# A change to a kernel

A Trainium2 kernel in raw Bass. Each change is traced through the code before it is run; then its result is given, and at the end why.

## The inputs

From the reference program:

~~~python
kernel_name = 'mk_adj_resnorm_d4_adj_r2_e2d566'
~~~

The reference program's inputs, by name, type and shape:

~~~text
x: float32 [4096, 128]
adj: float32 [4096, 4096]
L0_gnn_W_in: float32 [128, 128]
L0_gnn_W_out: float32 [128, 128]
L1_gnn_t: float32 [1]
L1_gnn_alpha: float32 [1]
L1_gnn_W: float32 [128, 128]
L1_gnn_b: float32 [128]
L2_gnn_W0: float32 [3, 128, 128]
L2_gnn_b0: float32 [128]
L2_gnn_W1: float32 [3, 128, 128]
L2_gnn_b1: float32 [128]
L3_gnn_beta1: float32 [1]
L3_gnn_beta2: float32 [1]
~~~

## The kernel

This version passes the check below. Parts that the changes do not touch are left out, as marked.

~~~python
import concourse.bass as bass
from concourse import mybir
from contextlib import ExitStack
def build_gnn_stack(nc, x, adj, w_in, w_out, alpha, w1t, b1, w2a, b2a, w2b, b2b, beta1, beta2, out):
    fp32 = mybir.dt.float32
    fp32r = mybir.dt.float32r
    ALU = mybir.AluOpType
    ACT = mybir.ActivationFunctionType
    AX = mybir.AxisListType
    P = 128
    N, D = x.shape
    NT = N // P
    Q = 32
    NA = P // Q
    RANGE = N // NA
    CH = 512
    NCH = N // CH
    TPC = CH // P
    GR = CH // Q
    NQ = 4
    QC = RANGE // NQ
    NU = 2 * NQ
    SETS = QC // Q // 2
    FR = 4
    TR = 4
    OC = N // 2
    OT = 2
    NO = NT // OT
    EPS = 1e-5
    NEG = -1e9
    LEAK = 0.3
    NORM_MIN2 = 1e-24
    KINDS = ["in", "l1", "cheb1", "cheb2", "cheb1", "cheb2f"]
    AGG_DVE = [1, 3, 5]
    X_PASSES = [0, 1, 3, 5]
    LN_PASSES = [0, 1, 5]
    ELU_PASSES = [3, 5]
    FOLD_PASSES = [0, 1, 2, 3, 4]
    def nth(passes, p, k):
        return NCH * passes.index(p) + k
    ctx = ExitStack()
    with ctx:
        def sb(name, shape, dt=fp32):
            return ctx.enter_context(nc.sbuf_tensor(name, shape, dt))
        def sem(name):
            return ctx.enter_context(nc.semaphore(name))
        sc = sb("sc", [P, 3])
        ident = sb("ident", [P, P])
# ... lines 49 to 56 left out
        with ExitStack() as passes_ctx:
            def sb_a(name, shape, dt=fp32):
                return passes_ctx.enter_context(nc.sbuf_tensor(name, shape, dt))
# ... lines 60 to 84 left out
        PT2 = 2 * P
        pt_h = sb("pt_h", [P, NT, PT2], fp32r)
        pt_l = sb("pt_l", [P, NT, PT2], fp32r)
        k_h = sb("k_h", [P, N], fp32r)
        k_l = sb("k_l", [P, N], fp32r)
        v_h = sb("v_h", [P, NT, D], fp32r)
        v_l = sb("v_l", [P, NT, D], fp32r)
        o_s = sb("o_s", [P, PT2])
# ... lines 93 to 95 left out
        hk = sb("hk", [P, PT2])
# ... lines 97 to 104 left out
        x3_d = nc.dram_tensor("x3_d", [N, D], fp32, kind="Internal").ap()
        h_d = nc.dram_tensor("h_d", [N, D], fp32, kind="Internal").ap()
        hk_d = nc.dram_tensor("hk_d", [P, N], fp32, kind="Internal").ap()
        psum = ctx.enter_context(nc.psum_tensor("psum", [P, 8, CH], fp32))
# ... lines 109 to 148 left out
        max_ready = sem("max_ready")
        exp_done = sem("exp_done")
        tp_done = sem("tp_done")
        ev_high = sem("ev_high")
        ev_low = sem("ev_low")
        k_high = sem("k_high")
        k_split = sem("k_split")
        v_high = sem("v_high")
        v_split = sem("v_split")
        q_raw = sem("q_raw")
        q_made = sem("q_made")
        qh_ready = sem("qh_ready")
        ql_ready = sem("ql_ready")
        pv_done = sem("pv_done")
        o_staged = sem("o_staged")
        ot_ready = sem("ot_ready")
        h_done = sem("h_done")
        h_ready = sem("h_ready")
        hs_ready = sem("hs_ready")
        hss_ready = sem("hss_ready")
# ... lines 169 to 172 left out
        hx_ready = sem("hx_ready")
        hk_ready = sem("hk_ready")
        hk_stored = sem("hk_stored")
        hk_free = sem("hk_free")
        x3_stored = sem("x3_stored")
# ... lines 178 to 182 left out
        def pairs(eng, body):
            body(0, 0)
            body(1, 1)
            with eng.Fori(1, NCH // 2) as m:
                body(m * 2, 0)
                body(m * 2 + 1, 1)
        def before(passes, p, k):
            whole = NCH * len([q for q in passes if q < p])
            return whole + k if p in passes else whole
        def wait_apart(eng, semaphore, value):
            eng.wait_ge(semaphore, value)
            eng.sem_inc(carried, 1)
        def wait_some(eng, semaphore, value):
            if not (isinstance(value, int) and value <= 0):
                eng.wait_ge(semaphore, value)
        def attention(eng, step):
            for tt in range(4):
                step(0, tt, True, tt >= 2, False)
            with eng.Fori(1, NT // 4 - 1) as g:
                for tt in range(4):
                    step(g, tt, True, True, tt % 2 == 0)
            for tt in range(4):
                step(NT // 4 - 1, tt, True, True, tt % 2 == 0)
            step(NT // 4, 0, False, True, True)
            step(NT // 4, 1, False, True, False)
            step(NT // 4, 2, False, False, True)
        def next_tile(g, tt):
            return (g, tt + 1) if tt < 3 else (g + 1, 0)
        def pt_cut(w, tt):
            return (slice(None), slice(4 * w, 4 * w + 4), slice(tt % 2 * P, (tt % 2 + 1) * P))
        def row(ap):
            return ap.rearrange("p a d -> p (a d)")
        class Steps:
            def __init__(self, eng, semaphore, base):
                self.eng, self.semaphore, self.base, self.n = eng, semaphore, base, 0
            def inc(self, instruction):
                instruction.then_inc(self.semaphore, 1)
                self.n += 1
            def wait(self):
                self.eng.wait_ge(self.semaphore, self.base + self.n)
        block = ctx.enter_context(nc.Block())
        @block.sync
        def _(sp):
            for sweep in range(2):
                for n in range(NO):
# ... lines 228 to 230 left out
                    src = adj[n * OT * P:(n + 1) * OT * P, sweep * OC:(sweep + 1) * OC]
                    sp.dma_start(ring[:, n % FR, :].rearrange("p (t c) -> p t c", t=OT),
                                 src.rearrange("(t p) c -> p t c", p=P)).then_inc(loaded[n % FR], 16)
            sp.wait_ge(o_pe, 2 * NO + FR)
            sp.wait_ge(o_act, OT * (2 * NO + FR))
            sp.wait_ge(o_dve, 2 * NO + FR)
            for p in range(6):
                with sp.Fori(0, NCH) as k:
                    for h in range(NQ):
                        wait_apart(sp, transposed, k * (2 * NQ) + (2 * NQ * NCH * p + 2 * h + 2))
                        for a in range(NA):
# ... lines 242 to 244 left out
                            sp.dma_start(dst, src.rearrange("(g q) c -> q g c", q=Q)).then_inc(loaded[h], 16)
            sp.wait_ge(transposed, 2 * NQ * NCH * 6 + 2 * FR)
            for layer in range(2):
                if layer == 1:
                    sp.wait_ge(pv_done, NT // 2)
                    sp.wait_ge(hk_stored, 16 * (NT // 2))
                    sp.dma_start(xt[:, :], hk_d).then_inc(h_loaded[0], 16)
                    sp.wait_ge(h_stored, 16 * (NT // 2))
                    sp.dma_start(xn[:, :, :], h_d.rearrange("(t p) d -> p t d", p=P)).then_inc(h_loaded[1], 16)
                with sp.Fori(0, NT // 4) as g:
                    for tt in range(4):
                        wait_apart(sp, tp_done, g * 32 + (8 * NT * layer + 8 * tt + 8))
                        sp.dma_start(ring[:, tt, :], adj[bass.ds(g * 4 * P + tt * P, P), :])\
                          .then_inc(loaded[tt], 16)
        N_CONSTS = 11
        LOADS_O = 2 * NO // FR * 16
        LOADS_P = LOADS_O + 6 * NCH * NA * 16
        @block.tensor
        def _(pe):
            pe.sem_inc(o_pe, FR)
            pe.sem_inc(mm_done, TR)
            pe.sem_inc(y_ready, 1)
# ... lines 267 to 272 left out
            with pe.Fori(0, 2) as sweep:
                pe.wait_ge(o_res, sweep + 1)
                for n in range(NO):
                    pe.wait_ge(loaded[n % FR], sweep * (LOADS_O // 2) + 16 * (n // FR + 1))
                    tile = ring[:, n % FR, :].rearrange("p (t c) -> p t c", t=OT)
                    for t in range(OT):
# ... lines 279 to 292 left out
            for p in range(6):
# ... lines 294 to 296 left out
                def multiply(k, parity, u):
                    pe.wait_ge(transposed, NU * NCH * p + k * NU + u + 1 + 2 * FR)
                    for s in range(SETS):
                        b = u * SETS + s
                        last = nc.tensor.matmul(psum[:, parity, :], xf[:, p % 2, b, :], tring[:, u % TR, s, :],
                                                start=(b == 0), stop=(b == NT - 1))
                    last.then_inc(mm_done, 1)
                def rows(k):
# ... lines 305 to 308 left out
                    for t in range(TPC):
                        o = psum[:, 2, t * D:(t + 1) * D]
                        cut = slice(t * P, (t + 1) * P)
                        if kind == "in":
                            last = nc.tensor.matmul(o, agg_s[:, cut], w_in_s[:, :], start=True, stop=True)
                        elif kind == "l1":
                            last = nc.tensor.matmul(o, agg_s[:, cut], w1_s[:, :], start=True, stop=True)
                        elif kind == "cheb1":
                            last = nc.tensor.transpose(o, agg_s[:, cut], ident[:, :])
                        else:
                            w = w2_s[:, (p - 3) // 2]
                            nc.tensor.matmul(o, st0[:, cut], w[:, 0, :], start=True, stop=False)
                            nc.tensor.matmul(o, st1[:, cut], w[:, 1, :], start=False, stop=False)
                            last = nc.tensor.matmul(o, agg_s[:, cut], w[:, 2, :], start=False, stop=True)
                    last.then_inc(y_ready, 1)
                def columns(k):
                    if p not in X_PASSES:
                        return
                    src = ys
                    if p == 5:
                        src = ns
                        pe.wait_ge(ns_ready, k + 1)
                    else:
                        pe.wait_ge(ys_ready, NCH * p + k + 1)
                    pe.wait_ge(xt_done, before(X_PASSES, p, k) + 1)
                    for t in range(TPC):
                        last = nc.tensor.transpose(psum[:, 3, t * P:(t + 1) * P], src[:, t, :], ident[:, :])
                    last.then_inc(x_ready, 1)
                def chunk(k, parity):
                    first = isinstance(k, int) and k == 0
                    for u in range(NU):
                        multiply(k, parity, u)
                        if u == 1 and not first:
                            rows(k - 1)
                    if not first:
                        columns(k - 1)
                pairs(pe, chunk)
                rows(NCH - 1)
                columns(NCH - 1)
            for layer in range(2):
                R0 = NT * layer
                G0 = NT // 2 * layer
                pe.wait_ge(k_split, 4 * (layer + 1))
                def step(g, tt, scores, back, pending):
                    if scores:
                        pe.wait_ge(ql_ready, g * 4 + (R0 + tt + 1))
                    for q in range(4):
                        if scores:
                            pe.wait_ge(s_masked, g * 16 + (4 * (R0 + tt) + q + 1))
                            slot = tt % 2
                            for weights, parts in ((q_h, (k_h, k_l)), (q_l, (k_h,))):
                                for c in range(2):
                                    j = (2 * q + c) * CH
                                    for part in parts:
                                        last = nc.tensor.matmul(psum[:, 2 * (q % 2) + c, :], weights[:, slot, :],
                                                                part[:, j:j + CH],
                                                                start=(weights is q_h and part is k_h),
                                                                stop=(weights is q_l), skip_group_check=True)
                            last.then_inc(s_ready, 1)
                        if q == 0 and pending:
                            G = g * 2 + (tt // 2 - 2)
                            pe.wait_ge(o_staged, G + (G0 + 1))
                            if layer == 0:
                                pe.wait_ge(hk_ready, G + 1)
                            else:
                                pe.wait_ge(h_ready, G + G0)
                            for t in range(2):
                                last = nc.tensor.transpose(psum[:, 7, t * P:(t + 1) * P],
                                                           o_s[:, t * P:(t + 1) * P], ident[:, :])
                            last.then_inc(ot_ready, 1)
                        if back:
                            if q == 0:
                                pe.wait_ge(exp_done, g * 4 + (R0 + tt - 1))
                            for w in (2 * q, 2 * q + 1):
                                pe.wait_ge(ev_low, g * 32 + (8 * (R0 + tt - 2) + w + 1))
                                for i in range(4):
                                    u = 4 * w + i
                                    last = nc.tensor.transpose(psum[:, 4 + w % 2, i * P:(i + 1) * P],
                                                               ring[:, (tt - 2) % 4, u * P:(u + 1) * P], ident[:, :])
                                last.then_inc(tp_done, 1)
                    if pending and layer == 0:
                        pe.wait_ge(hns_ready, g * 2 + (tt // 2 - 1))
                        for t in range(2):
                            last = nc.tensor.transpose(psum[:, 7, PT2 + t * P:PT2 + (t + 1) * P],
                                                       hz[:, t, :], ident[:, :])
                        last.then_inc(hx_ready, 1)
                    if back and tt % 2:
                        pe.wait_ge(ev_low, g * 32 + (8 * (R0 + tt - 1) + 2))
                        pe.wait_ge(v_split, 2 * (layer + 1))
                        for u in range(NT):
                            for v, probs in ((v_h, pt_h), (v_h, pt_l), (v_l, pt_h)):
                                last = nc.tensor.matmul(psum[:, 6, 0:PT2], v[:, u, :], probs[:, u, :],
                                                        start=(u == 0 and v is v_h and probs is pt_h),
                                                        stop=(u == NT - 1 and v is v_l))
                        last.then_inc(pv_done, 1)
                attention(pe, step)
        SWEEP_STEPS = NO * OT + 4
        POST_STEPS = {"in": 2, "l1": 3, "cheb1": 0, "cheb2": 1, "cheb2f": 6}
        H_STEPS = (2, 5)
        @block.vector
        def _(ve):
            ve.sem_inc(o_dve, FR)
            ve.sem_inc(o_res, 1)
            ve.sem_inc(transposed, 2 * FR)
            ve.sem_inc(y_used, 1)
            ve.sem_inc(s_masked, 2)
            ve.sem_inc(ev_low, 2)
            ve.wait_ge(x_in, 16 * (1 + NA))
            ve.wait_ge(consts, 16 * N_CONSTS)
            deg_c = psum[:, 4, 0:NT // 2]
            with ve.Fori(0, 2) as sweep:
                steps = Steps(ve, dve_step, sweep * SWEEP_STEPS)
                acc = psum[:, 4:8, :].rearrange("p b c -> p (b c)")
                for n in range(NO):
                    ve.wait_ge(loaded[n % FR], sweep * (LOADS_O // 2) + 16 * (n // FR + 1))
                    tile = ring[:, n % FR, :].rearrange("p (t c) -> p t c", t=OT)
                    for t in range(OT):
                        if n + t == 0:
                            ins = nc.vector.tensor_copy(acc, tile[:, t, :])
                        else:
                            steps.wait()
                            ins = nc.vector.tensor_tensor(acc, acc, tile[:, t, :], ALU.add)
# ... lines 431 to 450 left out
            steps = Steps(ve, dve_step, 2 * SWEEP_STEPS)
            ve.wait_ge(o_act, OT * (2 * NO + FR))
            ve.wait_ge(o_res, 3)
            deg = rowp[:, 0, :]
# ... lines 455 to 477 left out
            def moments(steps, src, tiles):
                for t in range(tiles):
                    last = nc.vector.bn_stats(stats[:, t, :], src[:, t, :])
                steps.inc(last)
                wait_apart(ve, steps.semaphore, steps.base + steps.n)
                for t in range(tiles):
                    last = nc.vector.bn_aggr(mv[:, t, :], stats[:, t, :])
                steps.inc(last)
                steps.wait()
                nc.vector.tensor_scalar(var_s[:, 0:tiles], mv[:, 0:tiles, 1], EPS, None, ALU.add).then_inc(var_ready, 1)
# ... lines 488 to 490 left out
                def transpose(k, u):
                    if u % 2 == 0:
                        ve.wait_ge(loaded[u // 2], LOADS_O + 16 * NA * (NCH * p + 1) + k * (16 * NA))
                    ve.wait_ge(mm_done, NU * NCH * p + k * NU + u + 1)
                    src = ring[:, u // 2, :].rearrange("p (g b q) -> p g b q", g=GR, q=Q)
                    src = src[:, :, u % 2 * SETS:(u % 2 + 1) * SETS, :]
                    dst = tring[:, u % TR].rearrange("p b (g q) -> p g b q", q=Q)
                    nc.vector.transpose(dst, src).then_inc(transposed, 1)
# ... lines 499 to 513 left out
                def ys_free(k):
                    wait_some(ve, xn_copied, before(LN_PASSES, p, k))
                    wait_some(ve, folded, before(FOLD_PASSES, p, k) * (16 * NA))
                    wait_some(ve, x_ready, before(X_PASSES, p, k))
                    if p == 5:
                        wait_some(ve, x3_stored, k * 16)
                def layernorm(k, p_index, src):
                    ve.wait_ge(rstd_ready, k + (p_index + 1))
                    for t in range(TPC):
                        last = nc.vector.tensor_scalar(ys[:, t, :], src[:, t, :], mv[:, t, 0:1], rstd[:, t:t + 1],
                                                       ALU.subtract, ALU.mult)
                    last.then_inc(ys_ready, 1)
# ... lines 526 to 609 left out
                def chunk(k, parity):
                    first = isinstance(k, int) and k == 0
                    for u in range(NU):
                        transpose(k, u)
                        if u == 1 and not first:
                            aggregate(k - 1, 1 - parity)
                        if 3 <= u <= 6 and not first:
                            epilogue(k - 1, u - 3)
# ... lines 618 to 626 left out
            for layer in range(2):
                R0 = NT * layer
                G0 = NT // 2 * layer
                def mask(g, tt):
                    ve.wait_ge(loaded[tt], LOADS_P + 16 * (NT // 4 * layer + 1) + g * 16)
                    nc.vector.tensor_scalar(ring[:, tt, :], ring[:, tt, :], 0.0, NEG, ALU.is_le, ALU.mult)\
                      .then_inc(masked, 1)
                def query_low(g, tt):
                    ve.wait_ge(qh_ready, g * 4 + (R0 + tt + 1))
                    nc.vector.tensor_tensor(q_l[:, tt % 2, :], q_f[:, 1, :], q_h[:, tt % 2, :].bitcast(fp32),
                                            ALU.subtract).then_inc(ql_ready, 1)
                def values_low(part):
                    ve.wait_ge(v_high, 2 * layer + part + 1)
                    half = slice(part * (NT // 2), (part + 1) * (NT // 2))
                    nc.vector.tensor_tensor(v_l[:, half, :], xn[:, half, :], v_h[:, half, :].bitcast(fp32),
                                            ALU.subtract).then_inc(v_split, 1)
                def finish(g, tt):
                    G = g * 2 + (tt // 2 - 2)
                    steps = Steps(ve, h_done, G * H_STEPS[layer] + h_base)
                    ve.wait_ge(ot_ready, G + (G0 + 2))
                    steps.inc(nc.vector.reciprocal(rsum[:, :], esum[:, bass.ds(G * 2, 2)]))
                    steps.wait()
                    for t in range(2):
                        last = nc.vector.tensor_scalar(hr[:, t, :], psum[:, 7, t * D:(t + 1) * D],
                                                       rsum[:, t:t + 1], None, ALU.mult)
                    last.then_inc(h_ready, 1)
                    ve.wait_ge(h_ready, G + (G0 + 1))
                    if layer == 0:
                        ve.wait_ge(hy_free, G + 1)
                        nc.vector.scalar_tensor_tensor(hy[:, :, :], hr[:, :, :], LEAK, hr[:, :, :],
                                                       ALU.mult, ALU.max).then_inc(hs_ready, 1)
                        ve.wait_ge(hs_ready, G + 1)
                        for t in range(2):
                            last = nc.vector.tensor_tensor_reduce(out=hr[:, t, :], in0=hy[:, t, :], in1=hy[:, t, :],
                                                                  scale=1.0, scalar=0.0, op0=ALU.mult, op1=ALU.add,
                                                                  accum_out=ss[:, t:t + 1])
                        steps.inc(last)
                        steps.wait()
                        nc.vector.tensor_scalar(ss[:, 0:2], ss[:, 0:2], NORM_MIN2, None, ALU.max)\
                          .then_inc(hss_ready, 1)
                        ve.wait_ge(hrn_ready, G + 1)
                        for t in range(2):
                            last = nc.vector.tensor_scalar(hz[:, t, :], hy[:, t, :], rn[:, t:t + 1], None, ALU.mult)
                        last.then_inc(hns_ready, 1)
                    else:
                        steps.inc(nc.vector.scalar_tensor_tensor(hy[:, :, :], hr[:, :, :], LEAK, hr[:, :, :],
                                                                 ALU.mult, ALU.max))
                        steps.wait()
                        ve.wait_ge(x3_loaded, G * 16 + 16)
                        steps.inc(nc.vector.tensor_tensor(hy[:, :, :], hy[:, :, :], x3_s[:, :, :], ALU.add))
                        steps.wait()
                        moments(steps, hy, 2)
                        ve.wait_ge(rstd_ready, G + (3 * NCH + 1))
                        ve.wait_ge(out_free, G + 1)
                        for t in range(2):
                            last = nc.vector.tensor_scalar(hz[:, t, :], hy[:, t, :], mv[:, t, 0:1], rstd[:, t:t + 1],
                                                           ALU.subtract, ALU.mult)
                        last.then_inc(out_ready, 1)
                    assert steps.n == H_STEPS[layer], steps.n
                def step(g, tt, scores, back, pending):
                    last_tile = isinstance(g, int) and g * 4 + tt == NT - 1
                    if scores:
                        ve.wait_ge(masked, g * 4 + (R0 + tt + 1))
                    for q in range(4):
                        if scores:
                            wait_apart(ve, s_ready, g * 16 + (4 * (R0 + tt) + q + 1))
                            b = 2 * (q % 2)
                            part = ring[:, tt, q * 2 * CH:(q + 1) * 2 * CH]
                            nc.vector.tensor_tensor_reduce(
                                out=part, in0=psum[:, b:b + 2, :].rearrange("p b c -> p (b c)"), in1=part,
                                scale=1.0, scalar=-3e38, op0=ALU.add, op1=ALU.max,
                                accum_out=mx[:, tt % 2, q:q + 1]).then_inc(s_masked, 1)
                        if back:
                            for w in (2 * q, 2 * q + 1):
                                ve.wait_ge(ev_high, g * 32 + (8 * (R0 + tt - 2) + w + 1))
                                cut = pt_cut(w, tt)
                                nc.vector.tensor_tensor(pt_l[cut], psum[:, 4 + w % 2, :].rearrange(
                                    "p (u i) -> p u i", i=P), pt_h[cut].bitcast(fp32), ALU.subtract)\
                                  .then_inc(ev_low, 1)
                        if q == 0 and scores and not last_tile:
                            query_low(*next_tile(g, tt))
                        if pending and q == 1:
                            finish(g, tt)
                    if scores:
                        ve.wait_ge(s_masked, g * 16 + (4 * (R0 + tt) + 6))
                        nc.vector.tensor_reduce(out=nmx[:, tt:tt + 1], in_=mx[:, tt % 2, :], axis=AX.X, op=ALU.max,
                                                negate=True).then_inc(max_ready, 1)
                        if not last_tile:
                            mask(*next_tile(g, tt))
                    if isinstance(g, int) and g == 0 and tt < 2:
                        values_low(tt)
                for part in range(4):
                    cut = slice(part * (N // 4), (part + 1) * (N // 4))
                    ve.wait_ge(k_high, 4 * layer + part + 1)
                    nc.vector.tensor_tensor(k_l[:, cut], xt[:, cut], k_h[:, cut].bitcast(fp32), ALU.subtract)\
                      .then_inc(k_split, 1)
                query_low(0, 0)
                mask(0, 0)
                attention(ve, step)
                h_base += NT // 2 * H_STEPS[layer]
        @block.scalar
        def _(act):
            act.sem_inc(o_act, OT * FR)
            act.sem_inc(xt_done, 1)
            act.sem_inc(hk_ready, 1)
            act.dma_start(xn[:, :, :], x.rearrange("(t p) d -> p t d", p=P)).then_inc(x_in, 16)
            for a in range(NA):
# ... lines 734 to 746 left out
            with act.Fori(0, 2) as sweep:
                for n in range(NO):
                    act.wait_ge(loaded[n % FR], sweep * (LOADS_O // 2) + 16 * (n // FR + 1))
                    tile = ring[:, n % FR, :].rearrange("p (t c) -> p t c", t=OT)
                    for t in range(OT):
                        act.wait_ge(o_act, sweep * (OT * NO) + (OT * (FR + n) + t))
                        nc.scalar.activation(junk, tile[:, t, :], ACT.Copy,
                                             accum_out=rowp[:, bass.ds(sweep, 1), n * OT + t:n * OT + t + 1]
                                             .rearrange("p a b -> p (a b)")).then_inc(o_act, 1)
                act.wait_ge(o_mm, sweep + 1)
                act.wait_ge(o_pe, sweep * NO + (NO + FR))
                nc.scalar.activation(out_s, psum[:, 0:4, :].rearrange("p b c -> p (b c)"), ACT.Copy)\
                  .then_inc(o_copied, 1)
                act.wait_ge(o_dve, sweep * NO + (NO + FR))
                nc.scalar.activation(col_s, psum[:, 4:8, :].rearrange("p b c -> p (b c)"), ACT.Copy)\
                  .then_inc(o_copied, 1)
            act.wait_ge(consts, 16 * N_CONSTS)
            for p in range(6):
                kind = KINDS[p]
                def stage(k, parity):
                    cut = bass.ds(k * CH, CH)
                    act.wait_ge(y_ready, k + (NCH * p + 1))
                    if kind in ("cheb2", "cheb2f"):
                        act.wait_ge(xt_done, before(X_PASSES, p, 0) + 1)
                        nc.scalar.activation(st0[:, :], xt[:, cut], ACT.Copy)
                        act.wait_ge(agg_act, NCH * p)
                        nc.scalar.activation(st1[:, :], t1t[:, cut], ACT.Copy).then_inc(agg_act, 1)
                        return
                    act.wait_ge(mm_done, k * NU + (NU * (NCH * p + 1) + TR))
# ... lines 776 to 778 left out
                    elif kind == "in":
                        nc.scalar.activation(agg_s[:, :], psum[:, parity, :], ACT.Copy).then_inc(agg_act, 1)
                    else:
                        wait_some(act, agg_act, NCH * p)
                        nc.scalar.activation(t1t[:, cut], psum[:, parity, :], ACT.Copy)
                        nc.scalar.activation(agg_s[:, :], psum[:, parity, :], ACT.Copy).then_inc(agg_act, 1)
                def elu(k):
                    if p in ELU_PASSES:
                        act.wait_ge(elu_in, k + (before(ELU_PASSES, p, 0) + 1))
                        nc.scalar.activation(ns[:, :, :], ns[:, :, :], ACT.Exp).then_inc(elu_out, 1)
                def columns(k):
                    if p in X_PASSES:
                        wait_apart(act, x_ready, k + (before(X_PASSES, p, 0) + 1))
                        nc.scalar.activation(xt[:, bass.ds(k * CH, CH)], psum[:, 3, :], ACT.Copy).then_inc(xt_done, 1)
                def chunk(k, parity):
                    stage(k, parity)
                    if not (isinstance(k, int) and k == 0):
                        columns(k - 1)
                    elu(k)
# ... lines 798 to 800 left out
            act.wait_ge(xn_copied, 3 * NCH)
            for layer in range(2):
                R0 = NT * layer
                G0 = NT // 2 * layer
                if layer == 1:
                    act.wait_ge(h_loaded[0], 16)
                for part in range(4):
                    cut = slice(part * (N // 4), (part + 1) * (N // 4))
                    nc.scalar.activation(k_h[:, cut], xt[:, cut], ACT.Copy).then_inc(k_high, 1)
                def query_high(g, tt):
                    act.wait_ge(q_made, g * 4 + (R0 + tt + 1))
                    nc.scalar.activation(q_h[:, tt % 2, :], q_f[:, 1, :], ACT.Copy).then_inc(qh_ready, 1)
                def step(g, tt, scores, back, pending):
                    last_tile = isinstance(g, int) and g * 4 + tt == NT - 1
                    G = g * 2 + (tt // 2 - 2)
                    if scores and not last_tile:
                        query_high(*next_tile(g, tt))
                    if pending:
                        act.wait_ge(pv_done, G + (G0 + 1))
                        act.wait_ge(ot_ready, G + (G0 + 1))
                        nc.scalar.activation(o_s[:, :], psum[:, 6, 0:PT2], ACT.Copy).then_inc(o_staged, 1)
                    if back:
                        if isinstance(g, int) and g == 0 and tt == 2:
                            act.wait_ge(v_split, 2 * (layer + 1))
                        for w in range(8):
                            act.wait_ge(tp_done, g * 32 + (8 * (R0 + tt - 2) + w + 1 + 8 * FR))
                            nc.scalar.activation(pt_h[pt_cut(w, tt)], psum[:, 4 + w % 2, :].rearrange(
                                "p (u i) -> p u i", i=P), ACT.Copy).then_inc(ev_high, 1)
                    if pending and layer == 0:
                        act.wait_ge(hk_free, G + 1)
                        act.wait_ge(hx_ready, G + 1)
                        nc.scalar.activation(hk[:, :], psum[:, 7, PT2:2 * PT2], ACT.Copy).then_inc(hk_ready, 1)
                    if scores:
                        act.wait_ge(max_ready, g * 4 + (R0 + tt + 1))
                        nc.scalar.activation(ring[:, tt, :], ring[:, tt, :], ACT.Exp, bias=nmx[:, tt:tt + 1],
                                             accum_out=esum[:, bass.ds(g * 4 + tt, 1)]).then_inc(exp_done, 1)
                query_high(0, 0)
                if layer == 1:
                    act.wait_ge(h_loaded[1], 16)
                for part in range(2):
                    half = slice(part * (NT // 2), (part + 1) * (NT // 2))
                    nc.scalar.activation(v_h[:, half, :], xn[:, half, :], ACT.Copy).then_inc(v_high, 1)
                attention(act, step)
        @block.gpsimd
        def _(pool):
            nc.gpsimd.memset(ones[:, :], 1.0).then_inc(ident_ready, 1)
            nc.gpsimd.memset(mhalf[:, :], -0.5).then_inc(ident_ready, 1)
            nc.gpsimd.memset(ident[:, :], 0.0).then_inc(ident_ready, 1)
            pool.wait_ge(ident_ready, 3)
            nc.gpsimd.affine_select(out=ident[:, :], in_=ident[:, :], compare_op=ALU.not_equal, fill=1.0,
                                    base=0, pattern=[[-1, P]], channel_multiplier=1).then_inc(ident_ready, 1)
            pool.sem_inc(hy_free, 1)
# ... lines 853 to 877 left out
            for layer in range(2):
                R0 = NT * layer
                def query(g, tt):
                    if not (layer == 0 and isinstance(g, int) and g * 4 + tt == 0):
                        pool.wait_ge(ql_ready, g * 4 + (R0 + tt))
                    cut = bass.ds(g * (4 * P) + tt * P, P)
                    nc.gpsimd.tensor_tensor(q_f[:, 0, :], k_h[:, cut].bitcast(fp32), k_l[:, cut].bitcast(fp32),
                                            ALU.add).then_inc(q_raw, 1)
                    wait_apart(pool, q_raw, g * 4 + (R0 + tt + 1))
                    nc.gpsimd.tensor_scalar(q_f[:, 1, :], q_f[:, 0, :], sc[:, 1 + layer:2 + layer], None, ALU.mult)\
                      .then_inc(q_made, 1)
                def x3_rows(G):
                    return bass.ds(G * PT2, PT2)
                def step(g, tt, scores, back, pending):
                    G = g * 2 + (tt // 2 - 2)
                    if scores and not (isinstance(g, int) and g * 4 + tt == NT - 1):
                        query(*next_tile(g, tt))
                    if pending and layer == 0:
                        wait_apart(pool, hs_ready, G + 1)
                        pool.dma_start(h_d[x3_rows(G), :].rearrange("(t p) d -> p t d", p=P), hy[:, :, :])\
                          .then_inc(h_stored, 16)
                        pool.wait_ge(hss_ready, G + 1)
                        nc.gpsimd.tensor_tensor(rn[:, 0:2], ss[:, 0:2], mhalf[:, 0:2], ALU.pow).then_inc(hrn_ready, 1)
                        pool.wait_ge(h_stored, G * 16 + 16)
                        pool.sem_inc(hy_free, 1)
                        wait_apart(pool, hk_ready, G + 2)
                        pool.dma_start(hk_d[:, x3_rows(G)], hk[:, :]).then_inc(hk_stored, 16)
                        pool.wait_ge(hk_stored, G * 16 + 16)
                        pool.sem_inc(hk_free, 1)
                    if pending and layer == 1:
                        pool.wait_ge(var_ready, G + (3 * NCH + 1))
                        nc.gpsimd.tensor_tensor(rstd[:, 0:2], var_s[:, 0:2], mhalf[:, 0:2], ALU.pow)\
                          .then_inc(rstd_ready, 1)
                        wait_apart(pool, out_ready, G + 1)
                        pool.dma_start(out[x3_rows(G), :].rearrange("(t p) d -> p t d", p=P), hz[:, :, :])\
                          .then_inc(out_done, 16)
                        if not (isinstance(g, int) and g * 2 + tt // 2 - 2 == NT // 2 - 1):
                            pool.dma_start(x3_s[:, :, :], x3_d[x3_rows(G + 1), :].rearrange("(t p) d -> p t d", p=P))\
                              .then_inc(x3_loaded, 16)
                        pool.wait_ge(out_done, G * 16 + 16)
                        pool.sem_inc(out_free, 1)
                pool.wait_ge(k_split, 4 * (layer + 1))
                if layer == 1:
                    pool.sem_inc(out_free, 1)
                    pool.dma_start(x3_s[:, :, :], x3_d[0:PT2, :].rearrange("(t p) d -> p t d", p=P))\
                      .then_inc(x3_loaded, 16)
                query(0, 0)
                attention(pool, step)
            pool.wait_ge(out_done, 16 * (NT // 2))
    return nc
_INS = ["x", "adj", "L0_gnn_W_in", "L0_gnn_W_out", "L1_gnn_alpha", "L1_gnn_W", "L1_gnn_b",
        "L2_gnn_W0", "L2_gnn_b0", "L2_gnn_W1", "L2_gnn_b1", "L3_gnn_beta1", "L3_gnn_beta2"]
def kernel(**inputs):
# ... lines 931 to 933 left out
    from concourse.bass_utils import run_bass_kernel_spmd
    nc = bacc.Bacc("TRN2", target_bir_lowering=False, num_devices=1)
    arrays, args = {}, []
    for name in _INS:
# ... lines 938 to 942 left out
        args.append(nc.dram_tensor(f"in_{name}_dram", a.shape, mybir.dt.from_np(a.dtype),
                                   kind="ExternalInput").ap())
    out = nc.dram_tensor("out_dram", (4096, 128), mybir.dt.float32, kind="ExternalOutput").ap()
# ... lines 946 to 949 left out
~~~

## The check

Each version is built for the chip and then run in the instruction-level simulator with its race detector on. The run must end, and the outputs must be finite and agree with the reference within bounds. A version can fail by a data race, a semaphore race, a deadlock, NaN or inf, wrong values, a read of memory that it has not written, or a refusal by the build. The simulator fills memory that was never written with NaN and refuses most reads of bytes that still belong to an earlier tile.

## Change 1, to the kernel above

~~~diff
--- before.py
+++ after.py
@@ -200,12 +200,11 @@
                 step(0, tt, True, tt >= 2, False)
             with eng.Fori(1, NT // 4 - 1) as g:
                 for tt in range(4):
-                    step(g, tt, True, True, tt % 2 == 0)
+                    step(g, tt, True, True, True)
             for tt in range(4):
-                step(NT // 4 - 1, tt, True, True, tt % 2 == 0)
-            step(NT // 4, 0, False, True, True)
-            step(NT // 4, 1, False, True, False)
-            step(NT // 4, 2, False, False, True)
+                step(NT // 4 - 1, tt, True, True, True)
+            for tt in range(4):
+                step(NT // 4, tt, False, tt < 2, True)
         def next_tile(g, tt):
             return (g, tt + 1) if tt < 3 else (g + 1, 0)
         def pt_cut(w, tt):
@@ -349,7 +348,15 @@
                 R0 = NT * layer
                 G0 = NT // 2 * layer
                 pe.wait_ge(k_split, 4 * (layer + 1))
-                def step(g, tt, scores, back, pending):
+                def product(block, last_of_all=False):
+                    for u in range(4 * block, 4 * block + 4):
+                        for v, probs in ((v_h, pt_h), (v_h, pt_l), (v_l, pt_h)):
+                            last = nc.tensor.matmul(psum[:, 6, 0:PT2], v[:, u, :], probs[:, u, :],
+                                                    start=(u == 0 and v is v_h and probs is pt_h),
+                                                    stop=(u == NT - 1 and v is v_l))
+                    if last_of_all:
+                        last.then_inc(pv_done, 1)
+                def step(g, tt, scores, back, ends):
                     if scores:
                         pe.wait_ge(ql_ready, g * 4 + (R0 + tt + 1))
                     for q in range(4):
@@ -365,42 +372,41 @@
                                                                 start=(weights is q_h and part is k_h),
                                                                 stop=(weights is q_l), skip_group_check=True)
                             last.then_inc(s_ready, 1)
-                        if q == 0 and pending:
-                            G = g * 2 + (tt // 2 - 2)
-                            pe.wait_ge(o_staged, G + (G0 + 1))
-                            if layer == 0:
-                                pe.wait_ge(hk_ready, G + 1)
-                            else:
-                                pe.wait_ge(h_ready, G + G0)
-                            for t in range(2):
-                                last = nc.tensor.transpose(psum[:, 7, t * P:(t + 1) * P],
-                                                           o_s[:, t * P:(t + 1) * P], ident[:, :])
-                            last.then_inc(ot_ready, 1)
-                        if back:
-                            if q == 0:
-                                pe.wait_ge(exp_done, g * 4 + (R0 + tt - 1))
-                            for w in (2 * q, 2 * q + 1):
+                        if back and q == 0:
+                            pe.wait_ge(exp_done, g * 4 + (R0 + tt - 1))
+                        for w in (2 * q, 2 * q + 1):
+                            if ends and tt % 2 == 0 and w < 4:
+                                pe.wait_ge(ev_low, g * 32 + (8 * (R0 + tt - 3) + w + 4 + 1 + 2))
+                                product(w + 4, last_of_all=(w == 3))
+                            if back:
                                 pe.wait_ge(ev_low, g * 32 + (8 * (R0 + tt - 2) + w + 1))
                                 for i in range(4):
                                     u = 4 * w + i
                                     last = nc.tensor.transpose(psum[:, 4 + w % 2, i * P:(i + 1) * P],
                                                                ring[:, (tt - 2) % 4, u * P:(u + 1) * P], ident[:, :])
                                 last.then_inc(tp_done, 1)
-                    if pending and layer == 0:
+                            if back and tt % 2 and w >= 4:
+                                if w == 4:
+                                    pe.wait_ge(v_split, 2 * (layer + 1))
+                                pe.wait_ge(ev_low, g * 32 + (8 * (R0 + tt - 2) + w - 4 + 1 + 2))
+                                product(w - 4)
+                    if ends and tt % 2 == 0:
+                        G = g * 2 + (tt // 2 - 2)
+                        pe.wait_ge(o_staged, G + (G0 + 1))
+                        if layer == 0:
+                            pe.wait_ge(hk_ready, G + 1)
+                        else:
+                            pe.wait_ge(h_ready, G + G0)
+                        for t in range(2):
+                            last = nc.tensor.transpose(psum[:, 7, t * P:(t + 1) * P],
+                                                       o_s[:, t * P:(t + 1) * P], ident[:, :])
+                        last.then_inc(ot_ready, 1)
+                    if ends and tt % 2 and layer == 0:
                         pe.wait_ge(hns_ready, g * 2 + (tt // 2 - 1))
                         for t in range(2):
                             last = nc.tensor.transpose(psum[:, 7, PT2 + t * P:PT2 + (t + 1) * P],
                                                        hz[:, t, :], ident[:, :])
                         last.then_inc(hx_ready, 1)
-                    if back and tt % 2:
-                        pe.wait_ge(ev_low, g * 32 + (8 * (R0 + tt - 1) + 2))
-                        pe.wait_ge(v_split, 2 * (layer + 1))
-                        for u in range(NT):
-                            for v, probs in ((v_h, pt_h), (v_h, pt_l), (v_l, pt_h)):
-                                last = nc.tensor.matmul(psum[:, 6, 0:PT2], v[:, u, :], probs[:, u, :],
-                                                        start=(u == 0 and v is v_h and probs is pt_h),
-                                                        stop=(u == NT - 1 and v is v_l))
-                        last.then_inc(pv_done, 1)
                 attention(pe, step)
         SWEEP_STEPS = NO * OT + 4
         POST_STEPS = {"in": 2, "l1": 3, "cheb1": 0, "cheb2": 1, "cheb2f": 6}
@@ -683,7 +689,7 @@
                                                            ALU.subtract, ALU.mult)
                         last.then_inc(out_ready, 1)
                     assert steps.n == H_STEPS[layer], steps.n
-                def step(g, tt, scores, back, pending):
+                def step(g, tt, scores, back, ends):
                     last_tile = isinstance(g, int) and g * 4 + tt == NT - 1
                     if scores:
                         ve.wait_ge(masked, g * 4 + (R0 + tt + 1))
@@ -703,15 +709,14 @@
                                 nc.vector.tensor_tensor(pt_l[cut], psum[:, 4 + w % 2, :].rearrange(
                                     "p (u i) -> p u i", i=P), pt_h[cut].bitcast(fp32), ALU.subtract)\
                                   .then_inc(ev_low, 1)
-                        if q == 0 and scores and not last_tile:
-                            query_low(*next_tile(g, tt))
-                        if pending and q == 1:
+                        if ends and tt % 2 and q == 1:
                             finish(g, tt)
                     if scores:
                         ve.wait_ge(s_masked, g * 16 + (4 * (R0 + tt) + 6))
                         nc.vector.tensor_reduce(out=nmx[:, tt:tt + 1], in_=mx[:, tt % 2, :], axis=AX.X, op=ALU.max,
                                                 negate=True).then_inc(max_ready, 1)
                         if not last_tile:
+                            query_low(*next_tile(g, tt))
                             mask(*next_tile(g, tt))
                     if isinstance(g, int) and g == 0 and tt < 2:
                         values_low(tt)
@@ -810,23 +815,24 @@
                 def query_high(g, tt):
                     act.wait_ge(q_made, g * 4 + (R0 + tt + 1))
                     nc.scalar.activation(q_h[:, tt % 2, :], q_f[:, 1, :], ACT.Copy).then_inc(qh_ready, 1)
-                def step(g, tt, scores, back, pending):
+                def step(g, tt, scores, back, ends):
                     last_tile = isinstance(g, int) and g * 4 + tt == NT - 1
                     G = g * 2 + (tt // 2 - 2)
-                    if scores and not last_tile:
-                        query_high(*next_tile(g, tt))
-                    if pending:
-                        act.wait_ge(pv_done, G + (G0 + 1))
-                        act.wait_ge(ot_ready, G + (G0 + 1))
-                        nc.scalar.activation(o_s[:, :], psum[:, 6, 0:PT2], ACT.Copy).then_inc(o_staged, 1)
-                    if back:
-                        if isinstance(g, int) and g == 0 and tt == 2:
+                    for w in range(8):
+                        if ends and tt % 2 == 0 and w == 4:
+                            act.wait_ge(pv_done, G + (G0 + 1))
+                            act.wait_ge(ot_ready, G + (G0 + 1))
+                            nc.scalar.activation(o_s[:, :], psum[:, 6, 0:PT2], ACT.Copy).then_inc(o_staged, 1)
+                        if w == 6 and scores and not last_tile:
+                            query_high(*next_tile(g, tt))
+                        if not back:
+                            continue
+                        if w == 0 and isinstance(g, int) and g == 0 and tt == 2:
                             act.wait_ge(v_split, 2 * (layer + 1))
-                        for w in range(8):
-                            act.wait_ge(tp_done, g * 32 + (8 * (R0 + tt - 2) + w + 1 + 8 * FR))
-                            nc.scalar.activation(pt_h[pt_cut(w, tt)], psum[:, 4 + w % 2, :].rearrange(
-                                "p (u i) -> p u i", i=P), ACT.Copy).then_inc(ev_high, 1)
-                    if pending and layer == 0:
+                        act.wait_ge(tp_done, g * 32 + (8 * (R0 + tt - 2) + w + 1 + 8 * FR))
+                        nc.scalar.activation(pt_h[pt_cut(w, tt)], psum[:, 4 + w % 2, :].rearrange(
+                            "p (u i) -> p u i", i=P), ACT.Copy).then_inc(ev_high, 1)
+                    if ends and tt % 2 and layer == 0:
                         act.wait_ge(hk_free, G + 1)
                         act.wait_ge(hx_ready, G + 1)
                         nc.scalar.activation(hk[:, :], psum[:, 7, PT2:2 * PT2], ACT.Copy).then_inc(hk_ready, 1)
@@ -888,23 +894,23 @@
                       .then_inc(q_made, 1)
                 def x3_rows(G):
                     return bass.ds(G * PT2, PT2)
-                def step(g, tt, scores, back, pending):
+                def step(g, tt, scores, back, ends):
                     G = g * 2 + (tt // 2 - 2)
                     if scores and not (isinstance(g, int) and g * 4 + tt == NT - 1):
                         query(*next_tile(g, tt))
-                    if pending and layer == 0:
+                    if ends and tt % 2 and layer == 0:
                         wait_apart(pool, hs_ready, G + 1)
                         pool.dma_start(h_d[x3_rows(G), :].rearrange("(t p) d -> p t d", p=P), hy[:, :, :])\
                           .then_inc(h_stored, 16)
                         pool.wait_ge(hss_ready, G + 1)
                         nc.gpsimd.tensor_tensor(rn[:, 0:2], ss[:, 0:2], mhalf[:, 0:2], ALU.pow).then_inc(hrn_ready, 1)
+                        wait_apart(pool, hk_ready, G + 2)
+                        pool.dma_start(hk_d[:, x3_rows(G)], hk[:, :]).then_inc(hk_stored, 16)
                         pool.wait_ge(h_stored, G * 16 + 16)
                         pool.sem_inc(hy_free, 1)
-                        wait_apart(pool, hk_ready, G + 2)
-                        pool.dma_start(hk_d[:, x3_rows(G)], hk[:, :]).then_inc(hk_stored, 16)
                         pool.wait_ge(hk_stored, G * 16 + 16)
                         pool.sem_inc(hk_free, 1)
-                    if pending and layer == 1:
+                    if ends and tt % 2 and layer == 1:
                         pool.wait_ge(var_ready, G + (3 * NCH + 1))
                         nc.gpsimd.tensor_tensor(rstd[:, 0:2], var_s[:, 0:2], mhalf[:, 0:2], ALU.pow)\
                           .then_inc(rstd_ready, 1)
~~~

### Trace

1. Hunks in order.
- `attention`: the last flag becomes True for every loop tile; the tail becomes four steps at g = NT//4, with back only for tt < 2. NT = 32, NCH = 8.
- PE: the PV product (bank 6) is split into 8 blocks of 4 tiles. Blocks 0–3 run in odd steps at w = 4..7, and blocks 4–7 in the next even step at w = 0..3. The o_s transpose (bank 7) moves to the end of the even step, and the hz transpose to the end of the odd step.
- DVE: `finish` moves to odd steps at q == 1; `query_low` moves after `max_ready`.
- ACT: the o_s copy moves to w == 4 of even steps, `query_high` to w == 6, and the hk copy to odd steps.
- Pool: the epilogue moves to odd steps, and the hk store now precedes the h_stored wait.

2. Flags and pairs. Prologue steps (0, 0..3) have ends False; back starts at tt = 2. `Fori(1, 7)` covers g = 1..6, then g = 7, then g = 8. G = g*2 + tt//2 − 2 gives 0 at g=1, tt=0 and tt=1; 1 at tt=2 and tt=3; 14 and 15 at g=8. Sixteen pairs result, matching NT//2.

3. PE block waits. Let T = R0 + 4g + tt. `ev_low` starts at 2, and w of step T brings it to 8(T−2) + w + 3. In an odd step, block b = w−4 waits 8(T−2) + b + 3, which is exactly evac b of this same step. At w = 4 the transposes of w = 0..4 were already issued, so evac 0 can finish. In an even step, block w+4 waits 8(T−3) + (w+4) + 3, evac w+4 of the previous (odd) step. Both are exact.

4. Does a block hold both halves of pt? Block b uses probs[:, 4b..4b+3, 0:256], tile parity 0 and 1. The even half came from step T−1, whose evacs precede in `ev_low` order. ACT's pt_h write precedes DVE's pt_l through `ev_high`, so `ev_low` covers both.

5. Can the next even step overwrite pt before blocks 4–7 read it? In even step T, ACT's evac w writes pt_h[4w..4w+3, 0:P] after `tp_done` for w. PE issues at w=0: product(4), then transpose w=0. Evac 0 overwrites block 0, which was read by product(0) in step T−1. PE matmuls complete in program order per the Trainium skill's TensorE page, so `tp_done` from a later transpose orders those reads. Evac 4 overwrites block 4, read at w=0 of step T, before transpose 4. For each w in 4..7, product(w) is issued at w−4, earlier. DVE's pt_l write follows `ev_high`, and so follows `tp_done`. Closed. In the odd step, evac w writes half 1 of block w; its last reader was in the preceding even step. Closed too.

6. Bank 6. product(0) with start occurs at odd T, w=4. ACT's o_s copy of the previous pair reads bank 6 in even step T−1 at w==4. At the end of step T−1, PE waits `o_staged` ≥ G+G0+1 before the o_s transposes, so bank 6 is free before product(0) of the next pair. For the first pair no earlier use exists; in layer 1 the g=8, tt=0 step did the same wait.

7. ACT at w == 4 waits `pv_done` ≥ G+G0+1. PE's increment is at w=3 of the same step, needing only `ev_low` of the prior step and transposes 0..2 after evacs w−2. ACT has done evacs 0..3 by then; evac 3 needs transpose 3, issued after product(7). No cycle. In tail step (8,2), back is False, yet product runs with ev_low 8(R0+34−3)+w+7: w=3 gives 8(R0+31)+10 = 8(R0+32)+2, exactly the layer's total of 8·32 plus 2. Met.

8. o_s itself: ACT writes o_s after `ot_ready` ≥ G+G0+1. finish waits `ot_ready` ≥ G+G0+2 for pair G, so an initial increment exists among unseen lines. G+G0+1 then means the prior pair's transposes are done. Closed.

9. Bank 7, low half, columns 0..255. PE's o_s transposes write it at the end of the even step. finish reads it in the next odd step after `ot_ready`. The upper half is written at the end of the odd step after `hns_ready`, so after finish has read. ACT reads the upper half in odd step T at its end, after `hx_ready`. Next o_s transposes: layer 0 waits `hk_ready` ≥ G+1; with the initial 1, that is pair G−1's hk copy. Both bank 7 readers are ordered.
Layer 1: waits `h_ready` ≥ G+G0, pair G−1's read by DVE. For layer 1, G=0 that is 16, all layer 0 pairs; but does ACT's hk copy of layer 0 pair 15 finish first? `hk_stored` 16·16 precedes the xt load, which precedes k_split. Closed.

10. finish position: DVE at q==1 in odd step, after the q=1 reduce and evacs 2, 3. It waits `ot_ready` from the end of PE's previous step: the PE needs `o_staged`, from ACT w=4 of that step. Fine. Layer 0 then waits `hrn_ready` (Pool) and `hy_free` ≥ G+1. Pool in that odd step first runs query(next), waiting `ql_ready` ≥ T, i.e. query_low of the current tile, done by DVE in the previous step. Met. q_f reuse: query writes q_f for T+1 while query_low(T) has finished, and query_high(T) precedes it.

11. Does Pool's reorder deadlock? Pool waits `hk_ready` ≥ G+2 before `hy_free`. hk_ready needs `hx_ready`, from PE at the odd step's end, needing `hns_ready`, which DVE gives in this finish. DVE waits `hy_free` ≥ G+1, which comes from pair G−1 (initial 1). Pair G−1 completes in the odd step two earlier. ACT's hk copy needs `hk_free` ≥ G+1, from pair G−1. PE reaches the odd step's end needing `s_masked` of this step from DVE before finish and `ev_low` of this step, the last of it from DVE after finish, none needing Pool beyond `hy_free` of pair G−1 and `hrn_ready`. But Pool now sits waiting until PE's odd step ends before issuing query(T+2).

12. Follow that. Odd step T: Pool did query(T+1) first, so `q_made` for T+1 is given; ACT's query_high(T+1) at w==6 is met. DVE query_low(T+1) comes after `max_ready` and needs `qh_ready` from ACT w==6. ACT w==6 is preceded by evacs 4, 5, needing PE transposes and no Exp of step T. PE's odd end then passes to step T+1, where it waits `ql_ready`(T+1). ACT: hk copy waits `hx_ready`, then Exp. No loop.

13. q_h slots. query_high(T+1) writes slot (tt+1)%2, last read by scores of T−1, whose PE work finished before `ql_ready`(T) could matter? ACT's evac in step T at w=5 waits `tp_done` issued after step T−1's score matmuls, so order holds with back. In steps (0,0),(0,1) no back exists: query_high for tile 1 and 2. Tile 2 writes slot 0, read by scores of tile 0. ACT waits `q_made`(2), Pool waits `ql_ready`(1), and DVE's query_low(1) now comes after `max_ready`(0), after `s_ready` of tile 0. Ordered. For q_l, query_low(T+1) follows s_ready of all T, covering T−1. Closed. Layer 1 start: query_high(0) follows `h_loaded`.

14. ring reuse: exp writes tile T; transposes of T−2 wait `exp_done` ≥ T−1. The first product must also wait v: at w==4 `v_split` 2(layer+1) is waited. In layer 1, v_h is overwritten by ACT after `h_loaded[1]`; the SP load waits 16 layer 0 `h_stored` and `pv_done` ≥ 16, so all products finished. DVE's values_low follows `v_high`. At (0,2) ACT's `v_split` wait precedes evacs; values_low(1) is at DVE step (0,1). Fine.

15. Semaphore races: is the last step's `hk_ready` shared? Pool's two stores use separate semaphores, and each is fully waited before the next pair. `var_ready`, `rstd_ready`: one pair per odd step. esum: finish reads columns 2G, 2G+1, written by exps of tiles 2G and 2G+1. `ot_ready` implies `o_staged`, `pv_done`, transposes behind `exp_done` of both. Closed.

16. hz in layer 0: rewritten by finish of G+1 after PE's transposes? DVE waits `ot_ready` for G+1, issued after hx transposes on PE. hr and hy are guarded by Pool's store via `hy_free`. ss: rewritten after the same `hy_free`, and `hrn_ready` of G was waited by DVE. rn read by DVE is followed by hns_ready, hx, hk_ready, then Pool. Layer 1: x3_s reload follows `out_ready`. Closed.

17. Final: DVE tail (8,1) runs evacs and finish(14); (8,3) finish(15) with no back. PE (8,2) ends with o_s transposes; (8,3) ends with hz. Pool's final `out_done` 256 is reached. The riskiest new access is product(w) sharing pt with the next tile's evacuation, closed by the `tp_done` wait for `w + 1 + 8 * FR`. The forecast is a pass, with residual risk in the race detector and omitted lines.

Verdict before the run: it passes the check (chance of passing: 80 in 100).

### Result

The version passed the check.

## Why change 1 passed

A near version failed with a data race:

~~~text
RaceCondition: Single-core race (core 0)
READ(pt_h) without proper synchronization with prior op WRITE(pt_h) which is Activation instruction #566, but this READ is only synchronized with Activation instructions through #565.
Prior Instruction I-10705 : ACT Activation wait:S[tp_done]>=287 out=[dt.float32r@pt_h_set+6272:[[8192, 128], [256, 4], [1, 128]]] in=[dt.float32@psum_set+2048:[[4096, 128], [1, 512]], 0, 1, 0] func=ActivationFunctionType.Copy  update:S[ev_high]++1
[cut]
~~~

From that version to this one:

~~~diff
--- before.py
+++ after.py
@@ -377,4 +377,5 @@
                         for w in (2 * q, 2 * q + 1):
                             if ends and tt % 2 == 0 and w < 4:
+                                pe.wait_ge(ev_low, g * 32 + (8 * (R0 + tt - 3) + w + 4 + 1 + 2))
                                 product(w + 4, last_of_all=(w == 3))
                             if back:
~~~

The place most easily broken is the read of `pt_h` and `pt_l` by `product(w + 4)` in an even step. It needs evacuations 4 to 7 of the previous odd step. With `back`, the neighbouring transpose waits imply this: the previous step's wait at w=7 covers evacuations 0..5, the wait at w=0 covers 0..6 and the one at w=1 covers 0..7. In the tail step (8,2) `back` is false, so no transpose waits exist. The highest `ev_low` wait of step (8,1), the transpose wait at w=7, covers only evacuations 0..5.

The kept line is `pe.wait_ge(ev_low, g * 32 + (8 * (R0 + tt - 3) + w + 4 + 1 + 2))`. At (8,2) in layer 0 it waits 255, 256, 257, 258; the last is 256 evacuations plus the initial 2.

The near version lacks that line. Its message names a write at offset 6272 = 24·256 + 128, which is block 6, odd half. Its `tp_done`>=287 gives 8·31 + 6 + 1 + 32, so g=8, tt=1, w=6, layer 0. Activation #566 is unsynchronized, while #565, w=5, is covered. The reader is therefore `product(6)` at (8,2), likely, since the message does not name the reading instruction.

The deciding rule, from code and message: PE must wait for the `ev_low` count of the block it reads. Chip behaviour of the near version: not run.

The trace in hindsight. The forecast was right. Steps 3 and 7 decided it: both recounted the `ev_low` waits, and step 7 checked (8,2).

False steps:
- Step 5: "its last reader was in the preceding even step". Blocks 0–3 were last read in the odd step T−2.
- Step 6: "the g=8, tt=0 step did the same wait". The last pair, G=15, is waited at tt=2. Its "no earlier use exists" is also false: the degree sweeps use bank 6 through `acc = psum[:, 4:8, :]`.
- Step 7: "needing only `ev_low` of the prior step and transposes 0..2". With `scores`, PE also waits for `ql_ready` and `s_masked` before w=3, and with `back` for `exp_done`.
- Step 10: "waiting `ql_ready` ≥ T". With T=R0+4g+tt the value is T+1.
- Step 16: "hr and hy are guarded by Pool's store via `hy_free`". `hr` is written before `ve.wait_ge(hy_free, G + 1)`; the printed uses are all on DVE.

Step 8 inferred an initial `ot_ready` increment from left-out lines; the pass supports it. Step 17's doubt about the race detector is settled for the simulator.

To carry over. When a matrix product is split across pipeline steps, check each block's read in the drain steps, where the neighbouring waits that implied its operands are no longer issued.
